# A change to a kernel

A Trainium2 kernel in raw Bass. Each change is traced through the code before it is run; then its result is given, and at the end why.

## The inputs

From the reference program:

~~~python
kernel_name = 'mk_decoder_preln_d1_seqx_r2_0d7545'
~~~

The reference program's inputs, by name, type and shape:

~~~text
x: float32 [16, 256, 512]
ctx_1024: float32 [16, 256, 512]
fside_BxSxS2_0: float32 [16, 256, 256]
L0_attn_Wr: float32 [1024, 512]
L0_attn_br: float32 [1024]
L0_attn_Wk: float32 [1024, 512]
L0_attn_bk: float32 [1024]
L0_attn_Wv: float32 [1024, 512]
L0_attn_bv: float32 [1024]
L0_attn_Wo: float32 [512, 1024]
L0_attn_bo: float32 [512]
L0_attn_time_decay: float32 [1024]
L0_attn_U: float32 [1024]
L0_xattn_Wq: float32 [512, 512]
L0_xattn_bq: float32 [512]
L0_xattn_Wk: float32 [512, 512]
L0_xattn_bk: float32 [512]
L0_xattn_Wv: float32 [512, 512]
L0_xattn_bv: float32 [512]
L0_xattn_Wo: float32 [512, 512]
L0_xattn_bo: float32 [512]
L0_ffn_W_r: float32 [512, 512]
L0_ffn_W_k: float32 [512, 512]
L0_ffn_W_v: float32 [512, 512]
L0_ffn_mu_r: float32 [512]
L0_ffn_mu_k: float32 [512]
~~~

## The kernel

This version passes the check below. Parts that the changes do not touch are left out, as marked.

~~~python
import math
from contextlib import ExitStack
import concourse.bass as bass
from concourse import mybir
F32 = mybir.dt.float32
F32R = mybir.dt.float32r
ALU = mybir.AluOpType
ACT = mybir.ActivationFunctionType
AX = mybir.AxisListType
P = 128
B, T, C = 16, 256, 512
BT = 2
# ... lines 13 to 15 left out
KC = C // P
H = 1024
HC = H // P
# ... lines 19 to 26 left out
def wait(eng, sem, value):
    if not isinstance(value, int) or value > 0:
        eng.wait_ge(sem, value)
def over_tiles(eng, body, tail=1):
# ... lines 31 to 35 left out
def is_first(i):
    return isinstance(i, int) and i == 0
def is_last(i):
    return isinstance(i, int) and i == NT - 1
def tile_of(dram, i):
    if isinstance(i, int):
        return dram[i * BT:(i + 1) * BT].rearrange("b (h p) c -> p (b h) c", p=P)
    return dram[bass.ds(i * BT, BT)].rearrange("b (h p) c -> p (b h) c", p=P)
def three(pe, out, pairs, before=None):
# ... lines 45 to 52 left out
def fold(pe, sh, a, b, banks, chunks, before=None):
    for e in chunks:
# ... lines 55 to 57 left out
        for j in (1, 0, 3, 2):
            if e == 0 and before:
                before(j)
            cols = slice(j * P, (j + 1) * P)
# ... lines 62 to 66 left out
class Shared:
    def __init__(self, nc, ctx):
        def sb(name, shape):
            return ctx.enter_context(nc.sbuf_tensor(name, shape, F32))
# ... lines 71 to 85 left out
        self.id_sb = sb("ident_sb", [P, P])
        self.xin, self.xres = sb("xin", [P, SUB, C]), sb("xres", [P, SUB, C])
        self.bcol = sb("bcol", [P, 3, KC])
        self.out_row = sb("out_row", [P, C])
        self.mu_sb = sb("mu_sb", [P, 2, KC])
        self.stats, self.mv = sb("stats", [P, SUB, 6]), sb("mv", [P, SUB, 2])
        self.rstd, self.half, self.eps = sb("rstd", [P, SUB]), sb("half", [P, SUB]), sb("eps", [P, SUB])
# ... lines 93 to 95 left out
        self.fold_hi = {m: self.slot(f"b_{m}_hi", F32R, j) for m, j in (("wq", 12), ("wk", 13), ("wv", 10), ("wo", 11))}
        self.fold_lo = {m: self.slot(f"b_{m}_lo", F32R, 2 * j) for j, m in enumerate(("wq", "wk", "wv", "wo"))}
        self.fold_high, self.wq_rest, self.wk_rest, self.fold_done, self.bias_left = (
            ctx.enter_context(nc.semaphore(n)) for n in ("fold_high", "wq_rest", "wk_rest", "fold_done", "bias_left"))
        self.qb = sb("qb", [P, KC])
        self.k_or_row = sb("k_or_row", [P, BT * (T + 2)])
        self.rk_row = self.k_or_row[:, 0:C]
        self.bqk = sb("bqk", [P, 1])
        self.bwide = self.slot("bwide", F32, 8)
# ... lines 105 to 108 left out
        self.x2_in = ctx.enter_context(nc.semaphore("x2_in"))
    def slot(self, name, dt, j, n=1):
        return self.nc.alloc_sbuf_tensor_at(name, [P, n * KC, C], dt,
                                             offset=self.slot_base + j * KC * C * 4)
def attention_pass(nc, sh, x, w_kvr, wo_t, cols, bo_b, trem, scanmask, ident, x1, cross):
    with ExitStack() as ctx:
        def sb(name, shape, dt=F32):
            return ctx.enter_context(nc.sbuf_tensor("a_" + name, shape, dt))
        def sem(name):
            return ctx.enter_context(nc.semaphore("a_" + name))
# ... lines 119 to 125 stand in the diff
        xt_lo = (sh.slot("a_xt_lo", F32R, 13), sb("xu_lo", [P, KC, N], F32R))
        bo_sb, trem_sb, mask_sb = sb("bo", [P, C]), sb("trem", [P, T]), sb("mask", [P, BT * (T + 1)])
        col = sb("col", [P, 5, HC])
        nbr, buk, negw = (sb(n, [P, HC]) for n in ("nbr", "buk", "negw"))
        shift, nmr = sb("shift", [P, 1]), sb("nmr", [P, SUB])
        eu, euv, yy = (sb(n, [P, BT, T]) for n in ("eu", "euv", "yy"))
        ee, ss, sv = (sb(n, [P, BT * (T + 1)]) for n in ("ee", "ss", "sv"))
        y_hi, y_lo = sb("y_hi", [P, 2, N], F32R), sb("y_lo", [P, 2, N], F32R)
# ... lines 134 to 136 left out
        flat = lambda a: a[:, :, :].rearrange("p b t -> p (b t)")
        ps = {m: sh.bank[j][:, :].rearrange("p (b t) -> p b t", b=BT) for j, m in enumerate(WM)}
        work, acc = sh.bank[3], sh.bank[4:]
        work3 = work[:, :].rearrange("p (b t) -> p b t", b=BT)
        def turn_bank(i, k):
# ... lines 142 to 148 stand in the diff
        mixed = {m: sem("mixed_" + m) for m in WM}
        edge_k, edge_v = sem("edge_k"), sem("edge_v")
        eu_exp, e_exp, r_exp, ln_done, rc_done, yhi_done, xhi_done, whi_done, normed = (
            sem(n) for n in ("eu_exp", "e_exp", "r_exp", "ln_done", "rc_done", "yhi_done", "xhi_done", "whi_done",
                             "normed"))
        arg_done, eu_clip, e_clip, ev_done, euv_done, s_scan, sv_scan, t_done, d_done, q_done, rd_done, y_done = (
            sem(n) for n in ("arg_done", "eu_clip", "e_clip", "ev_done", "euv_done", "s_scan", "sv_scan", "t_done",
                             "d_done", "q_done", "rd_done", "y_done"))
        xlo_done, st_done, mv_done, res_done, setup = (
            sem(n) for n in ("xlo_done", "st_done", "mv_done", "res_done", "setup"))
        bwide_done, dots_done = sem("bwide_done"), sem("dots_done")
        b_done, a_done, ylo_done, veps_done, nmean_done, rstd_made, rstd_done, bo_added, consts_set = (
# ... lines 161 to 174 stand in the diff
                body(i, 1)
                body(i + 1, 0)
            body(NT - 1, 1)
        block = ctx.enter_context(nc.Block())
        @block.sync
# ... lines 180 to 198 stand in the diff
                sp.wait_ge(res_done, i * SUB)
                sp.dma_start(tile_of(x1, i - 1), xres[:, :, :]).then_inc(stored, 16)
                sp.wait_ge(stored, i * 16)
                sp.dma_start(xres[:, :, :], tile_of(x, i)).then_inc(res_in, 16)
            for i in (NT - 1, NT):
                sp.wait_ge(res_done, i * SUB)
                sp.dma_start(tile_of(x1, i - 1), xres[:, :, :]).then_inc(stored, 16)
                if i < NT:
                    sp.wait_ge(stored, i * 16)
                    sp.dma_start(xres[:, :, :], tile_of(x, i)).then_inc(res_in, 16)
                    for m in WM:
                        sp.wait_ge(proj[m], i * HC + KC)
                    for m in ("wq", "wk", "wv", "wo"):
                        sp.dma_start(sh.fold_raw[m][:, :, :], cross[m]).then_inc(sh.fold_in, 16)
                    sp.wait_ge(turned, NT * KC)
                    sp.dma_start(xin[:, :, :], tile_of(x1, 0)).then_inc(sh.x1_in, 16)
# ... lines 215 to 217 left out
        def _(pe):
            te = nc.tensor
            def turn(i, k):
                wait(pe, normed, i * SUB + SUB)
                if not is_first(i):
                    wait(pe, xlo_done, i * KC + k)
                    wait(pe, y_done, (i - 1) * HC + 3 + k)
                for s in range(SUB):
                    last = te.transpose(turn_bank(i, k)[:, s * P:(s + 1) * P], xin[:, s, k * P:(k + 1) * P],
                                        id_sb[:, :])
                last.then_inc(turned, 1)
# ... lines 229 to 231 left out
            def project(m, i, par, c):
                g = i * HC + c
                def split(k):
                    wait(pe, xlo_done, i * KC + k + 1)
                if is_first(i):
                    pe.wait_ge(wlo_done[m], c + 1)
                wait(pe, {"k": arg_done, "v": ev_done, "r": d_done}[m], g)
                three(te, flat(ps[m]), [operands(m, par, c, k) for k in range(KC)],
                      split if c == 0 and m == "k" else None).then_inc(proj[m], 1)
            def output(i, c):
                g = i * HC + c
                if is_first(i):
                    pe.wait_ge(wlo_done["o"], c + 1)
# ... lines 245 to 262 left out
            raw = sh.fold_raw
            pe.wait_ge(consts_in, 16 * NCONST)
            for k in range(KC):
                turn(0, k)
            def body(i, par):
                for c in range(HC):
# ... lines 269 to 272 left out
                    if is_last(i) and c == HC - 1:
# ... lines 274 to 276 left out
                        bias_product(sh.bank[0][:, :], lambda e: wide(2, e),
                                     lambda e: raw["wk"][:, e, :]).then_inc(sh.bias_folded, 1)
                    if c >= LAG:
                        output(i, c - LAG)
                    elif not is_first(i):
                        output(i - 1, HC + c - LAG)
            in_pairs(pe, body)
            pe.wait_ge(ev_done, LAST)
            bias_product(sh.bank[1][:, :], lambda e: wide(0, e),
                         lambda e: raw["wq"][:, e, :]).then_inc(sh.bias_folded, 1)
            output(NT - 1, HC - 2)
            pe.wait_ge(dots_done, 1 + KC)
            one = mask_sb[:, 1:2]
            te.matmul(sh.bank[0][:, 0:1], wide(3, 0), one, start=True, stop=True).then_inc(sh.bias_folded, 1)
            pe.wait_ge(d_done, LAST)
            bias_product(sh.bank[2][:, :], lambda e: wide(1, e),
                         lambda e: raw["wo"][:, e, :]).then_inc(sh.bias_folded, 1)
# ... lines 294 to 298 left out
            fold(te, sh, "wq", "wk", sh.bank, (0,), bank_left)
            output(NT - 1, HC - 1)
            fold(te, sh, "wq", "wk", sh.bank, range(1, KC)).then_inc(sh.fold_done, 1)
        @block.scalar
        def _(act):
# ... lines 304 to 311 stand in the diff
                sc.activation(xin[:, s, :], xin[:, s, :], ACT.Identity, bias=nmr[:, s:s + 1],
                              scale=rstd[:, s:s + 1]).then_inc(normed, 1)
            def xt_high(i, par, k):
                wait(act, turned, i * KC + k + 1)
                if not is_first(i):
                    wait(act, proj["r"], (i - 1) * HC)
                sc.activation(xt_hi[par][:, k, :], turn_bank(i, k)[:, :], ACT.Copy).then_inc(xhi_done, 1)
            def leave(m, g):
# ... lines 320 to 328 left out
                sc.activation(u3[:, :, 1:], ps[m][:, :, :], ACT.Copy, scale=MIX[m]).then_inc(left[m], 1)
            def edge(m, g, done):
                act.wait_ge(mixed[m], g + 1)
                sc.activation(ps[m][:, :, T - 1:T], u3[:, :, T - 1:T], ACT.Copy).then_inc(done, 1)
            def exp_u(g, c):
# ... lines 334 to 336 left out
                sc.activation(eu[:, :, :], ps["k"][:, :, :], ACT.Exp, bias=buk[:, c:c + 1]).then_inc(eu_exp, 1)
            def exp_e(g, c):
                act.wait_ge(arg_done, g + 1)
                sc.activation(ee3[:, :, 1:], ee3[:, :, 1:], ACT.Exp, bias=col[:, 1, c:c + 1]).then_inc(e_exp, 1)
            def exp_r(g, c):
                act.wait_ge(mixed["r"], g + 1)
                sc.activation(ps["r"][:, :, 0:T - 1], ps["r"][:, :, 0:T - 1], ACT.Exp, bias=nbr[:, c:c + 1],
                              scale=-1.0).then_inc(r_exp, 1)
                sc.activation(ps["r"][:, :, T - 1:T], u3[:, :, T - 1:T], ACT.Exp, bias=nbr[:, c:c + 1],
                              scale=-1.0).then_inc(r_exp, 1)
            def log_d(g, evicted):
# ... lines 348 to 350 left out
                sc.activation(work3[:, :, :], ss3[:, :, 0:T], ACT.Ln, scale=2.0 ** -LN_SHIFT).then_inc(ln_done, 1)
            def first_reciprocal(g):
                act.wait_ge(ln_done, g + 1)
                sc.activation(work3[:, :, :], work3[:, :, :], ACT.Exp, scale=-1.0,
                              bias=shift[:, 0:1]).then_inc(rc_done, 1)
            def y_high(g, c):
                act.wait_ge(y_done, g + 1)
                wait(act, wo_done, g - 1)
                sc.activation(y_hi[:, c % 2, :], flat(yy), ACT.Copy).then_inc(yhi_done, 1)
            for s in range(SUB):
                normalise(0, s)
            for n in range(4):
# ... lines 363 to 368 stand in the diff
                for c in range(HC):
# ... lines 370 to 378 stand in the diff
                    edge("k", g, edge_k)
                    exp_u(g, c)
                    leave("v", g)
                    exp_e(g, c)
                    if back:
# ... lines 384 to 389 stand in the diff
                    exp_r(g, c)
                    k = c - 3
                    if 0 <= k < KC and ahead:
                        xt_high(i + 1, 1 - par, k)
                        log_d(g, (i + 1) * KC + k + 1)
                    else:
                        log_d(g, 0)
            def fold_split_high(e, a, b):
                for m in (a, b):
                    sc.activation(sh.fold_hi[m][:, e, :], sh.fold_raw[m][:, e, :], ACT.Copy).then_inc(sh.fold_high, 1)
# ... lines 400 to 404 left out
            y_high(LAST - 1, HC - 1)
            act.wait_ge(proj["r"], LAST)
            for e in range(KC):
                fold_split_high(e, "wv", "wo")
        @block.vector
        def _(dve):
# ... lines 411 to 417 stand in the diff
                ve.tensor_tensor(xt_lo[par][:, k, :], turn_bank(i, k)[:, :], xt_hi[par][:, k, :].bitcast(F32),
                                 ALU.subtract).then_inc(xlo_done, 1)
            def mix(m, g):
                dve.wait_ge(left[m], g + 1)
                ve.scalar_tensor_tensor(out=ps[m][:, :, 0:T - 1], in0=ps[m][:, :, 1:T], scalar=1.0 - MIX[m],
                                        in1=u3[:, :, 0:T - 1], op0=ALU.mult, op1=ALU.add).then_inc(mixed[m], 1)
            def decayed(g, c):
                dve.wait_ge(eu_exp, g + 1)
                ve.scalar_tensor_tensor(out=ee3[:, :, 1:],
                                        in0=trem_sb[:, :].unsqueeze(1).to_broadcast([P, BT, T]),
# ... lines 428 to 433 left out
            def scan_e(g):
                dve.wait_ge(e_clip, g + 1)
                ve.tensor_tensor_scan(ss[:, :], mask_sb[:, :], ee[:, :], 0.0, ALU.mult, ALU.add).then_inc(s_scan, 1)
            def weigh(g, c):
                dve.wait_ge(edge_v, g + 1)
                wait(dve, a_done, g)
                ve.scalar_tensor_tensor(out=euv[:, :, :], in0=ps["v"][:, :, :], scalar=col[:, 2, c:c + 1],
                                        in1=eu[:, :, :], op0=ALU.add, op1=ALU.mult).then_inc(euv_done, 1)
                dve.wait_ge(s_scan, g + 1)
                ve.scalar_tensor_tensor(out=ee3[:, :, 1:], in0=ps["v"][:, :, :], scalar=col[:, 2, c:c + 1],
                                        in1=ee3[:, :, 1:], op0=ALU.add, op1=ALU.mult).then_inc(ev_done, 1)
            def scan_ev(g):
                dve.wait_ge(ev_done, g + 1)
                ve.tensor_tensor_scan(sv[:, :], mask_sb[:, :], ee[:, :], 0.0, ALU.mult, ALU.add).then_inc(sv_scan, 1)
# ... lines 448 to 466 left out
            def statistics(i, s):
                if is_first(i):
                    dve.wait_ge(x0_in[s], 16)
                elif s == 0:
                    dve.wait_ge(x_in, i * 16)
                ve.bn_stats(stats[:, s, :], xin[:, s, :]).then_inc(st_done, 1)
# ... lines 473 to 475 left out
            def residual(i, subs):
                if 0 in subs:
                    wait(dve, wo_done, i * HC + HC)
                    wait(dve, bo_added, i + 1)
                for s in subs:
                    ve.tensor_tensor(xres[:, s, :], xres[:, s, :], acc[s][:, :], ALU.subtract).then_inc(res_done, 1)
# ... lines 482 to 484 left out
                statistics(0, s)
            dve.wait_ge(st_done, SUB)
            aggregate(0)
            dve.wait_ge(consts_in, 16 * NCONST)
# ... lines 489 to 496 stand in the diff
                dve.wait_ge(proj["v"], (NT - 1) * HC + KC)
                for j, b in enumerate((1, 2, 0)):
                    ve.tensor_copy(sh.bwide[:, j, :].rearrange("p (k r) -> p k r", k=KC),
                                   sh.bcol[:, b, :].unsqueeze(2).to_broadcast([P, KC, P])
                                   ).then_inc(bwide_done, 1)
                ve.tensor_tensor_reduce(out=sh.bwide[:, 3, C - KC:], in0=sh.bcol[:, 0, :],
# ... lines 503 to 505 left out
                ve.tensor_copy(sh.bwide[:, 3, 0:P], sh.bqk[:, 0:1].to_broadcast([P, P])
                               ).then_inc(bwide_done, 1)
            def body(i, par):
                for c in range(HC):
# ... lines 510 to 518 stand in the diff
                    decayed(g, c)
                    if back:
# ... lines 521 to 528 stand in the diff
                    weigh(g, c)
                    mix("r", g)
                    scan_ev(g)
                    one_plus(g)
# ... lines 533 to 538 stand in the diff
                    if c == 1:
                        if ahead:
                            dve.wait_ge(st_done, (i + 1) * SUB + SUB)
                        if not is_first(i):
                            residual(i - 1, (0, 1))
                        if ahead:
                            aggregate(i + 1)
                    if is_last(i) and c == HC - 2:
# ... lines 547 to 553 left out
            for c in range(KC):
                dve.wait_ge(dots_done, c + 1)
                ve.tensor_tensor_reduce(out=sh.bwide[:, 3, P:2 * P], in0=sh.bank[0][:, c * P:(c + 1) * P],
                                        in1=id_sb[:, :], scale=1.0, scalar=0.0, op0=ALU.mult, op1=ALU.add,
# ... lines 558 to 575 left out
        def _(pool):
            gp = nc.gpsimd
            def rstd_of(i):
                wait(pool, mv_done, i * SUB + SUB)
                wait(pool, normed, i * SUB)
                gp.tensor_tensor(rstd[:, :], mv[:, :, 1], eps[:, :], ALU.add).then_inc(veps_done, 1)
                gp.tensor_scalar(nmr[:, :], mv[:, :, 0], -1.0, None, ALU.mult).then_inc(nmean_done, 1)
                pool.wait_ge(veps_done, i + 1)
                gp.tensor_tensor(rstd[:, :], rstd[:, :], half[:, :], ALU.pow).then_inc(rstd_made, 1)
                pool.wait_ge(nmean_done, i + 1)
                pool.wait_ge(rstd_made, i + 1)
# ... lines 587 to 593 stand in the diff
                pool.wait_ge(s_scan, g + 1)
                gp.tensor_tensor(ss3[:, :, 0:T], ss3[:, :, 0:T], eu[:, :, :], ALU.add).then_inc(b_done, 1)
            def above(g):
                pool.wait_ge(euv_done, g + 1)
                pool.wait_ge(sv_scan, g + 1)
                gp.tensor_tensor(sv3[:, :, 0:T], sv3[:, :, 0:T], euv[:, :, :], ALU.add).then_inc(a_done, 1)
            def y_rest(g, c):
                pool.wait_ge(yhi_done, g + 1)
                gp.tensor_tensor(y_lo[:, c % 2, :], flat(yy), y_hi[:, c % 2, :].bitcast(F32),
# ... lines 603 to 609 stand in the diff
                    last.then_inc(bo_added, 1)
            gp.memset(half[:, :], -0.5).then_inc(consts_set, 1)
            gp.memset(shift[:, :], -LN_SHIFT * math.log(2.0)).then_inc(consts_set, 1)
# ... lines 613 to 633 stand in the diff
                        add_bias(i, (c - HC + SUB,))
                if is_first(i):
                    add_bias(i, range(SUB))
            def fold_split_rest(m, e):
                pool.wait_ge(sh.fold_high, 2 * KC * (m == "wo") + 2 * e + 2)
                gp.tensor_tensor(sh.fold_lo[m][:, e, :], sh.fold_raw[m][:, e, :], sh.fold_hi[m][:, e, :].bitcast(F32),
# ... lines 640 to 643 left out
            y_rest(LAST - 1, HC - 1)
# ... lines 645 to 647 left out
            for e in range(KC):
                fold_split_rest("wo", e)
def cross_pass(nc, sh, x1, ctx_in, ctx_t, fside, x2, ffn):
    with ExitStack() as ctx:
        def sb(name, shape, dt=F32):
            return ctx.enter_context(nc.sbuf_tensor("b_" + name, shape, dt))
        def sem(name):
            return ctx.enter_context(nc.semaphore("b_" + name))
        SCALE = 1.0 / math.sqrt(32.0)
        m_hi, m_lo, l_hi, l_lo, xt_hi, xt_lo = (
            sh.slot("b_" + n, F32R, j) for n, j in (("m_hi", 1), ("m_lo", 3), ("l_hi", 5), ("l_lo", 7),
                                                    ("xt_hi", 10), ("xt_lo", 11)))
        ct, cx = sh.slot("b_ct", F32, 8), sh.slot("b_cx", F32, 9)
        out_row, id_sb, xin, xres, stats, mv, rstd, half, eps = (
            sh.out_row, sh.id_sb, sh.xin, sh.xres, sh.stats, sh.mv, sh.rstd, sh.half, sh.eps)
        qb, rk_row, bqk = sh.qb, sh.rk_row, sh.bqk
        row_product = sb("row_product", [P, C])
        q_hi, q_lo = sh.slot("b_q_hi", F32R, 12), sh.slot("b_q_lo", F32R, 13)
        ct_hi, ct_lo = sb("ct_hi", [P, KC, N], F32R), sb("ct_lo", [P, KC, N], F32R)
# ... lines 667 to 673 left out
        x_in, res_in, cx_in, ct_in, fs_in = (sem(n) for n in ("x_in", "res_in", "cx_in", "ct_in", "fs_in"))
        stored = sh.x2_stored
        fold_done, fold_left = sh.fold_done, sem("fold_left")
        turned, q_proj, sc_done, pt_done, pc_done, out_done = (
            sem(n) for n in ("turned", "q_proj", "sc_done", "pt_done", "pc_done", "out_done"))
        xhi_done, qhi_done, exp_done, pthi_done, pchi_done, cxhi_done, cthi_done, mlhi_done = (
            sem(n) for n in ("xhi_done", "qhi_done", "exp_done", "pthi_done", "pchi_done", "cxhi_done", "cthi_done",
                             "mlhi_done"))
        xlo_done, qlo_done, sc_left, mx_done, nb_done, rinv_done, ptlo_done, pclo_done, res_done = (
            sem(n) for n in ("xlo_done", "qlo_done", "sc_left", "mx_done", "nb_done", "rinv_done", "ptlo_done",
                             "pclo_done", "res_done"))
        st_done, mv_done, normed, rq_made, rq_moved = (
            sem(n) for n in ("st_done", "mv_done", "normed", "rq_made", "rq_moved"))
        veps_done, rstd_done, bo_added, cxlo_done, ctlo_done = (
            sem(n) for n in ("veps_done", "rstd_done", "bo_added", "cxlo_done", "ctlo_done"))
        fwhi_done = sem("fwhi_done")
# ... lines 690 to 704 left out
        def _(sp):
            sp.dma_start(ct[:, :, :], ct_view(0)).then_inc(ct_in, 16)
            sp.dma_start(fs[:, :, :], fs_view(0)).then_inc(fs_in, 16)
            sp.dma_start(cx[:, :, :], tile_of(ctx_in, 0)).then_inc(cx_in, 16)
            sp.wait_ge(sh.x1_stored, 16 * NT)
            sp.dma_start(xres[:, :, :], tile_of(x1, 0)).then_inc(res_in, 16)
            sp.wait_ge(turned, KC)
            sp.wait_ge(rq_made, SUB)
            sp.dma_start(xin[:, :, :], tile_of(x1, 1)).then_inc(x_in, 16)
            sp.wait_ge(turned, 2 * KC)
            sp.wait_ge(rq_made, 2 * SUB)
            sp.dma_start(xin[:, :, :], tile_of(x1, 2)).then_inc(x_in, 16)
# ... lines 717 to 722 left out
            def body(i):
                more = not is_last(i)
                if more:
                    sp.wait_ge(cxlo_done, (i + 1) * SUB)
                    sp.dma_start(cx[:, :, :], tile_of(ctx_in, i + 1)).then_inc(cx_in, 16)
                    sp.wait_ge(sc_left, i * SUB + SUB)
                    sp.dma_start(fs[:, :, :], fs_view(i + 1)).then_inc(fs_in, 16)
                if not isinstance(i, int) or i <= NT - 3:
# ... lines 731 to 733 left out
                    sp.wait_ge(turned, i * KC + 3 * KC)
                    if isinstance(i, int) and i == NT - 3:
                        sp.dma_start(xin[:, :, :], tile_of(x2, 0)).then_inc(sh.x2_in, 16)
                    else:
                        sp.dma_start(xin[:, :, :], tile_of(x1, i + 3)).then_inc(x_in, 16)
                if is_last(i):
                    sp.wait_ge(sh.ffn_turned, KC)
                    sp.dma_start(xin[:, :, :], tile_of(x2, 1)).then_inc(sh.x2_in, 16)
                sp.wait_ge(res_done, i * SUB + SUB)
                sp.dma_start(tile_of(x2, i), xres[:, :, :]).then_inc(stored, 16)
                if more:
                    sp.wait_ge(stored, i * 16 + 16)
                    sp.dma_start(xres[:, :, :], tile_of(x1, i + 1)).then_inc(res_in, 16)
            over_tiles(sp, body, 3)
        @block.tensor
        def _(pe):
# ... lines 750 to 752 left out
            def turn(i, k):
# ... lines 754 to 764 left out
                last.then_inc(turned, 1)
# ... lines 766 to 781 left out
            def query(i, c):
                early = isinstance(i, int) and i < 2
                def split(k):
# ... lines 785 to 793 left out
                three(te, bank[c % 2][:, :],
                      [((cut(m_hi, k, c), cut(m_lo, k, c)), (xt_hi[:, k, :], xt_lo[:, k, :]))
                       for k in range(KC)], split if c == 0 and early else None).then_inc(q_proj, 1)
            def scores(i, s):
                def split(k):
# ... lines 799 to 810 left out
                three(te, bank[s][:, 0:T],
                      [((cut(q_hi, k, s), cut(q_lo, k, s)), (ct_hi[:, k, keys], ct_lo[:, k, keys]))
                       for k in range(KC)], split if s == 0 and is_first(i) else None).then_inc(sc_done, 1)
# ... lines 814 to 856 left out
            fold(te, sh, "wv", "wo", acc, (KC - 1,)).then_inc(fold_done, 1)
# ... lines 858 to 893 left out
        def _(act):
            sc = nc.scalar
            def x_high(i, k):
                wait(act, turned, i * KC + k + 1)
                sc.activation(xt_hi[:, k, :], turn_bank(i, k)[:, :], ACT.Copy).then_inc(xhi_done, 1)
            def q_high(i, c):
                wait(act, q_proj, i * KC + c + 1)
                sc.activation(q_hi[:, c, :], bank[c % 2][:, :], ACT.Identity, bias=qb[:, c:c + 1]).then_inc(qhi_done, 1)
            def context_high(i, k):
                wait(act, ct_in, i * 16 + 16)
                wait(act, sc_done, i * SUB)
                sc.activation(ct_hi[:, k, :], ct[:, k, :], ACT.Copy).then_inc(cthi_done, 1)
            def context_high2(i, s):
                wait(act, cx_in, i * 16 + 16)
                wait(act, pc_done, i * KC)
                sc.activation(cx_hi[:, s, :], cx[:, s, :], ACT.Copy).then_inc(cxhi_done, 1)
            def ffn_high(m, k):
# ... lines 911 to 913 left out
                sc.activation(ffn_slots(m)[0][:, k, :], ffn_slots(m)[1][:, k, :], ACT.Copy).then_inc(fwhi_done, 1)
# ... lines 915 to 920 left out
            def probs_high(i, b):
                wait(act, pt_done, i * BT + b + 1)
                sc.activation(pt_hi[:, b, :], bank[2 + b][:, :], ACT.Copy).then_inc(pthi_done, 1)
            def pc_high(i, c):
                wait(act, pc_done, i * KC + c + 1)
                sc.activation(pc_hi[:, c, :], bank[c % 2][:, :], ACT.Copy).then_inc(pchi_done, 1)
            def leave_ffn(k):
# ... lines 928 to 930 left out
                sc.activation(sh.xt[:, k, :, 1:], bank[2 + k % 2][:, :].rearrange("p (b t) -> p b t", b=BT),
                              ACT.Copy).then_inc(sh.xt_left, 1)
            def mixed_high_ffn(k):
                act.wait_ge(sh.r_mixed, k + 1)
                act.wait_ge(sc_done, NT * SUB)
                sc.activation(sh.mr_hi[:, k, :], sh.mixed["r"][:, k, :], ACT.Copy).then_inc(sh.r_high, 1)
            def fold_high(n):
                act.wait_ge(fold_done, n // KC + 1)
                dst = (m_hi, l_hi)[n // KC][:, n % KC, :]
                sc.activation(dst, sh.bank[n][:, :], ACT.Copy).then_inc(mlhi_done, 1)
# ... lines 941 to 992 left out
        def _(dve):
            ve = nc.vector
            def rest(out, src, high, done):
                ve.tensor_tensor(out, src, high.bitcast(F32), ALU.subtract).then_inc(done, 1)
# ... lines 997 to 1028 left out
            def residual(i):
# ... lines 1030 to 1032 left out
                for s in range(SUB):
                    ve.scalar_tensor_tensor(out=xres[:, s, :], in0=acc[s][:, :], scalar=rinv[:, s:s + 1],
                                            in1=xres[:, s, :], op0=ALU.mult, op1=ALU.add).then_inc(res_done, 1)
            def statistics(i, subs=range(SUB)):
# ... lines 1037 to 1042 left out
                else:
                    wait(dve, x_in, i * 16)
                for s in subs:
                    ve.bn_stats(stats[:, s, :], xin[:, s, :]).then_inc(st_done, 1)
# ... lines 1047 to 1155 left out
            for s in range(SUB):
                ve.bn_stats(stats[:, s, :], xin[:, s, :]).then_inc(sh.ffn_stats, 1)
        @block.gpsimd
        def _(pool):
            gp = nc.gpsimd
            def rstd_of(i):
                wait(pool, mv_done, i * SUB + SUB)
                wait(pool, normed, i * SUB)
                gp.tensor_tensor(rstd[:, :], mv[:, :, 1], eps[:, :], ALU.add).then_inc(veps_done, 1)
                wait(pool, veps_done, i + 1)
                gp.tensor_tensor(rstd[:, :], rstd[:, :], half[:, :], ALU.pow).then_inc(rstd_done, 1)
# ... lines 1167 to 1180 left out
            def add_bias(i):
                wait(pool, res_in, i * 16 + 16)
# ... lines 1183 to 1194 left out
            def body(i):
# ... lines 1196 to 1200 left out
                if not is_last(i):
                    for s in range(SUB):
                        context_rest2(i + 1, s)
                    if isinstance(i, int) and i == NT - TAIL:
# ... lines 1205 to 1209 left out
                        gp.memset(sh.xt[:, :, :, 0:1], 0.0).then_inc(sh.margin, 1)
            over_tiles(pool, body, TAIL)
def ffn_pass(nc, sh, x2, x3):
    with ExitStack() as ctx:
        def sb(name, shape, dt=F32):
            return ctx.enter_context(nc.sbuf_tensor("c_" + name, shape, dt))
        def sem(name):
            return ctx.enter_context(nc.semaphore("c_" + name))
        WM = "rkv"
        w_hi, w_lo = sh.ffn_hi, sh.ffn_lo
        mu_sb, id_sb, xin, xres, stats, mv, rstd, half, eps = (
# ... lines 1221 to 1229 left out
        x_in, res_in, stored = sh.x2_in, sem("res_in"), sem("stored")
        turned, r_proj, k_proj, v_done = sh.ffn_turned, sh.r_proj, sem("k_proj"), sem("v_done")
        xt_left = sh.xt_left
        e_exp, ln_done, rc_done, relu_done, square_done, khi_done, klo_done = (
            sem(n) for n in ("e_exp", "ln_done", "rc_done", "relu_done", "square_done", "khi_done", "klo_done"))
        diffed = sh.diffed
        mix_done = {"r": sh.r_mixed, "k": sem("mix_done_k")}
        mhi_done = {"r": sh.r_high, "k": sem("mhi_done_k")}
        mlo_done = {"r": sh.r_rest, "k": sem("mlo_done_k")}
        capped, rd_done, newton, gated, res_done, odd_res = (
            sem(n) for n in ("capped", "rd_done", "newton", "gated", "res_done", "odd_res"))
        st_done = sh.ffn_stats
        mv_done, normed, veps_done, rstd_done = (sem(n) for n in ("mv_done", "normed", "veps_done", "rstd_done"))
# ... lines 1243 to 1245 left out
        def _(sp):
            sp.wait_ge(sh.x2_stored, 16 * NT)
            sp.dma_start(xres[:, :, :], tile_of(x2, 0)).then_inc(res_in, 16)
            def body(i):
                if not isinstance(i, int) or i < NT - TAIL:
                    sp.wait_ge(turned, i * KC + 2 * KC)
                    sp.dma_start(xin[:, :, :], tile_of(x2, i + 2)).then_inc(x_in, 16)
                if is_last(i):
                    for s in range(SUB):
# ... lines 1255 to 1258 left out
                        sp.dma_start(tile_of(x3, i)[:, s:s + 1, :], xres[:, s:s + 1, :]).then_inc(stored, 16)
                    sp.wait_ge(stored, (NT - 1 + SUB) * 16)
                else:
                    sp.wait_ge(res_done, i * SUB + SUB)
                    sp.dma_start(tile_of(x3, i), xres[:, :, :]).then_inc(stored, 16)
                    sp.wait_ge(stored, i * 16 + 16)
                    sp.dma_start(xres[:, :, :], tile_of(x2, i + 1)).then_inc(res_in, 16)
            over_tiles(sp, body, TAIL)
        @block.tensor
        def _(pe):
# ... lines 1269 to 1271 left out
            def turn(i, k):
# ... lines 1273 to 1277 left out
                last.then_inc(turned, 1)
# ... lines 1279 to 1288 left out
            def key(i, c):
                def split(k):
# ... lines 1291 to 1295 left out
                three(te, bank[c % 2][:, :],
                      [((cut(w_hi["k"], k, c), cut(w_lo["k"], k, c)), (m_hi["k"][:, k, :], m_lo["k"][:, k, :]))
                       for k in range(KC)], split if c == 0 else None).then_inc(k_proj, 1)
# ... lines 1299 to 1326 left out
        def _(act):
            sc = nc.scalar
            def leave(i, k):
                wait(act, turned, i * KC + k + 1)
                for m in "rk":
                    wait(act, mix_done[m], (i - 1) * KC + k + 1)
                sc.activation(xt[:, k, :, 1:], seqs(bank[2 + k % 2][:, :]), ACT.Copy).then_inc(xt_left, 1)
            def mixed_high(m, i, k):
# ... lines 1335 to 1337 left out
                sc.activation(m_hi[m][:, k, :], mixed[m][:, k, :], ACT.Copy).then_inc(mhi_done[m], 1)
            def exp_r(i, s):
                wait(act, capped, i * SUB + s + 1)
                sc.activation(gate[:, s, :], gate[:, s, :], ACT.Exp, scale=-1.0).then_inc(e_exp, 1)
            def first_reciprocal(i, s):
                wait(act, e_exp, i * SUB + s + 1)
                wait(act, res_done, (i - 1) * SUB + s + 1)
                sc.activation(grec[:, s, :], gate[:, s, :], ACT.Ln, bias=1.0).then_inc(ln_done, 1)
                wait(act, ln_done, i * SUB + s + 1)
                sc.activation(grec[:, s, :], grec[:, s, :], ACT.Exp, scale=-1.0).then_inc(rc_done, 1)
            def relu_square(i, c):
# ... lines 1349 to 1351 left out
                sc.activation(ka[:, c % 2, :], bank[c % 2][:, :], ACT.Relu).then_inc(relu_done, 1)
                wait(act, relu_done, g + 1)
                sc.activation(ka[:, c % 2, :], ka[:, c % 2, :], ACT.Square).then_inc(square_done, 1)
# ... lines 1355 to 1357 left out
                sc.activation(k_hi[:, c, :], ka[:, c % 2, :], ACT.Copy).then_inc(khi_done, 1)
# ... lines 1359 to 1463 left out
        def _(pool):
            gp = nc.gpsimd
# ... lines 1466 to 1504 left out
        sh = Shared(nc, ctx)
# ... lines 1506 to 1556 left out
~~~

## The check

Each version is built for the chip and then run in the instruction-level simulator with its race detector on. The run must end, and the outputs must be finite and agree with the reference within bounds. A version can fail by a data race, a semaphore race, a deadlock, NaN or inf, wrong values, a read of memory that it has not written, or a refusal by the build. The simulator fills memory that was never written with NaN and refuses most reads of bytes that still belong to an earlier tile.

## Change 1, to the kernel above

~~~diff
--- before.py
+++ after.py
@@ -119,7 +119,12 @@
         WM = "kvr"
         w_hi = {m: sh.slot(f"a_w{m}_hi", F32R, 2 * j, 2) for j, m in enumerate(WM)}
         w_lo = {m: sh.slot(f"a_w{m}_lo", F32R, 6 + 2 * j, 2) for j, m in enumerate(WM)}
-        wo_hi, wo_lo = sb("wo_hi", [P, HC, C], F32R), sb("wo_lo", [P, HC, C], F32R)
+        w_raw = {m: sh.slot(f"a_w{m}_raw", F32, 6 + 2 * j, 2) for j, m in enumerate(WM)}
+        wo_base = -(-nc.sbuf_base // 32) * 32
+        sb("wo", [P, 2, HC, C])
+        wo_hi = nc.alloc_sbuf_tensor_at("a_wo_hi", [P, HC, C], F32R, offset=wo_base)
+        wo_lo = nc.alloc_sbuf_tensor_at("a_wo_lo", [P, HC, C], F32R, offset=wo_base + HC * C * 4)
+        wo_raw = nc.alloc_sbuf_tensor_at("a_wo_raw", [P, HC, C], F32, offset=wo_base + HC * C * 4)
         xin, xres, id_sb, stats, mv, rstd, half, eps = (
             sh.xin, sh.xres, sh.id_sb, sh.stats, sh.mv, sh.rstd, sh.half, sh.eps)
         xt_hi = (sh.slot("a_xt_hi", F32R, 12), sb("xu_hi", [P, KC, N], F32R))
@@ -142,7 +147,7 @@
             return acc[k] if is_first(i) else work
         consts_in, x_in, res_in, stored = sem("consts_in"), sem("x_in"), sem("res_in"), sh.x1_stored
         x0_in = [sem(f"x0_in{s}") for s in range(SUB)]
-        stage_in = [sem(f"stage_in{j}") for j in range(4)]
+        chunks_in = [sem(f"chunks_in{j}") for j in range(4)]
         proj = {m: sem("proj_" + m) for m in WM}
         wo_done, turned = sem("wo_done"), sem("turned")
         left = {m: sem("left_" + m) for m in WM}
@@ -161,14 +166,22 @@
             sem(n) for n in ("b_done", "a_done", "ylo_done", "veps_done", "nmean_done", "rstd_made", "rstd_done",
                              "bo_added", "consts_set"))
         wlo_done = {m: sem("wlo_done_" + m) for m in "kvro"}
-        NCONST = 5
-        STAGED = 4 * HC
+        NCONST = 4
+        AHEAD = 2
         LAST = NT * HC
         def piece(n):
             c, m = divmod(n, 4)
             if m == 3:
                 return wo_t[c], wo_hi[:, c, :], wo_lo[:, c, :]
             return w_kvr[WM[m]][c], w_hi[WM[m]][:, c, :], w_lo[WM[m]][:, c, :]
+        def raw(n):
+            c, m = divmod(n, 4)
+            return (wo_raw if m == 3 else w_raw[WM[m]])[:, c, :]
+        def group(c):
+            return c if c < 2 else 2 if c < 4 else 3
+        def wait_piece(eng, n):
+            j = group(n // 4)
+            eng.wait_ge(chunks_in[j], 64 * (1, 1, 2, 4)[j])
         def in_pairs(eng, body):
             body(0, 0)
             with eng.Fori(1, NT - 1, 2) as i:
@@ -180,19 +193,15 @@
         def _(sp):
             for s in range(SUB):
                 sp.dma_start(xin[:, s:s + 1, :], tile_of(x, 0)[:, s:s + 1, :]).then_inc(x0_in[s], 16)
-            for dst, src in ((col[:, :, :], cols), (trem_sb[:, :], trem), (mask_sb[:, :], scanmask),
-                             (id_sb[:, :], ident), (bo_sb[:, :], bo_b)):
+            for dst, src in ((id_sb[:, :], ident), (col[:, :, :], cols), (trem_sb[:, :], trem),
+                             (mask_sb[:, :], scanmask)):
                 sp.dma_start(dst, src).then_inc(consts_in, 16)
-            for n in range(STAGED):
-                if n >= 4:
-                    sp.wait_ge(wlo_done["kvro"[n % 4]], n // 4)
-                sp.dma_start(xres[:, n % 4, :], piece(n)[0]).then_inc(stage_in[n % 4], 16)
-                if n == 7:
-                    sp.wait_ge(turned, KC)
-                    sp.dma_start(xin[:, :, :], tile_of(x, 1)).then_inc(x_in, 16)
-            for m in "kvro":
-                sp.wait_ge(wlo_done[m], HC)
+            for n in range(4 * HC):
+                sp.dma_start(raw(n), piece(n)[0]).then_inc(chunks_in[group(n // 4)], 16)
+            sp.dma_start(bo_sb[:, :], bo_b).then_inc(res_in, 16)
             sp.dma_start(xres[:, :, :], tile_of(x, 0)).then_inc(res_in, 16)
+            sp.wait_ge(turned, KC)
+            sp.dma_start(xin[:, :, :], tile_of(x, 1)).then_inc(x_in, 16)
             with sp.Fori(1, NT - 1) as i:
                 sp.wait_ge(turned, i * KC + KC)
                 sp.dma_start(xin[:, :, :], tile_of(x, i + 1)).then_inc(x_in, 16)
@@ -304,8 +313,8 @@
             sc = nc.scalar
             sc.preload_act_table_set(TABLES)
             def split_high(n):
-                act.wait_ge(stage_in[n % 4], 16 * (n // 4 + 1))
-                sc.activation(piece(n)[1], xres[:, n % 4, :], ACT.Copy).then_inc(whi_done, 1)
+                wait_piece(act, n)
+                sc.activation(piece(n)[1], raw(n), ACT.Copy).then_inc(whi_done, 1)
             def normalise(i, s):
                 if s == 0:
                     act.wait_ge(rstd_done, i + 1)
@@ -363,6 +372,8 @@
                 split_high(n)
             for k in range(KC):
                 xt_high(0, 0, k)
+            for n in range(4, 4 * AHEAD):
+                split_high(n)
             act.wait_ge(setup, 4)
             act.wait_ge(consts_set, 3)
             def body(i, par):
@@ -370,9 +381,6 @@
                     g = i * HC + c
                     back = c > 0 or not is_first(i)
                     ahead = not is_last(i)
-                    if is_first(i) and c < HC - 1:
-                        for m in range(4):
-                            split_high(4 * (c + 1) + m)
                     leave("k", g)
                     if back:
                         first_reciprocal(g - 1)
@@ -384,6 +392,9 @@
                         y_high(g - 1, (c - 1) % HC)
                     edge("v", g, edge_v)
                     leave("r", g)
+                    if is_first(i) and c < HC - AHEAD:
+                        for m in range(4):
+                            split_high(4 * (c + AHEAD) + m)
                     if c == 2 and ahead:
                         for s in range(SUB):
                             normalise(i + 1, s)
@@ -411,7 +422,7 @@
             ve = nc.vector
             def split_rest(n):
                 dve.wait_ge(whi_done, n + 1)
-                ve.tensor_tensor(piece(n)[2], xres[:, n % 4, :], piece(n)[1].bitcast(F32),
+                ve.tensor_tensor(piece(n)[2], raw(n), piece(n)[1].bitcast(F32),
                                  ALU.subtract).then_inc(wlo_done["kvro"[n % 4]], 1)
             def xt_rest(i, par, k):
                 wait(dve, xhi_done, i * KC + k + 1)
@@ -489,8 +500,10 @@
             ve.tensor_scalar(nbr[:, :], col[:, 0, :], -1.0, None, ALU.mult).then_inc(setup, 1)
             ve.tensor_tensor(buk[:, :], col[:, 1, :], col[:, 4, :], ALU.add).then_inc(setup, 1)
             ve.tensor_scalar(negw[:, :], col[:, 3, :], 0.0, -1.0, ALU.max, ALU.mult).then_inc(setup, 1)
+            split_rest(0)
             for k in range(KC):
                 xt_rest(0, 0, k)
+            split_rest(4)
             dve.wait_ge(setup, 4)
             def wide_biases():
                 dve.wait_ge(sh.bias_in, 32)
@@ -510,9 +523,6 @@
                     g = i * HC + c
                     back = c > 0 or not is_first(i)
                     ahead = not is_last(i)
-                    split = is_first(i) and c < HC - 1
-                    if split:
-                        split_rest(4 * (c + 1))
                     mix("k", g)
                     if back:
                         quotient(g - 1)
@@ -521,8 +531,6 @@
                         refine(g - 1)
                     if c == 2 and not is_first(i):
                         residual(i - 1, (2, 3))
-                    if split:
-                        split_rest(4 * (c + 1) + 3)
                     mix("v", g)
                     clip(g)
                     scan_e(g)
@@ -533,6 +541,8 @@
                     if 3 <= c < 3 + KC and ahead:
                         xt_rest(i + 1, 1 - par, c - 3)
                     denominator(g)
+                    if is_first(i) and c < HC - AHEAD:
+                        split_rest(4 * (c + AHEAD))
                     if c < 2 and ahead:
                         statistics(i + 1, 2 * c)
                         statistics(i + 1, 2 * c + 1)
@@ -587,7 +597,7 @@
                 gp.tensor_tensor(nmr[:, :], nmr[:, :], rstd[:, :], ALU.mult).then_inc(rstd_done, 1)
             def split_rest(n):
                 pool.wait_ge(whi_done, n + 1)
-                gp.tensor_tensor(piece(n)[2], xres[:, n % 4, :], piece(n)[1].bitcast(F32),
+                gp.tensor_tensor(piece(n)[2], raw(n), piece(n)[1].bitcast(F32),
                                  ALU.subtract).then_inc(wlo_done["kvro"[n % 4]], 1)
             def below(g):
                 pool.wait_ge(eu_clip, g + 1)
@@ -603,7 +613,7 @@
                                  ALU.subtract).then_inc(ylo_done, 1)
             def add_bias(i, subs):
                 if 0 in subs:
-                    pool.wait_ge(res_in, i * 16 + 16)
+                    pool.wait_ge(res_in, i * 16 + 32)
                 for s in subs:
                     last = gp.tensor_tensor(xres[:, s, :], xres[:, s, :], bo_sb[:, :], ALU.add)
                 if SUB - 1 in subs:
@@ -613,21 +623,19 @@
             gp.memset(eps[:, :], LN_EPS).then_inc(consts_set, 1)
             pool.wait_ge(consts_set, 3)
             rstd_of(0)
-            for n in range(4):
-                split_rest(n)
-            pool.wait_ge(consts_in, 16 * NCONST)
+            for n in range(1, 4 * AHEAD):
+                if n % 4:
+                    split_rest(n)
             def body(i, par):
                 for c in range(HC):
                     g = i * HC + c
-                    split = is_first(i) and c < HC - 1
-                    if split:
-                        split_rest(4 * (c + 1) + 1)
                     below(g)
                     above(g)
                     if c > 0 or not is_first(i):
                         y_rest(g - 1, (c - 1) % HC)
-                    if split:
-                        split_rest(4 * (c + 1) + 2)
+                    if is_first(i) and c < HC - AHEAD:
+                        for m in range(1, 4):
+                            split_rest(4 * (c + AHEAD) + m)
                     if c == 1 and not is_last(i):
                         rstd_of(i + 1)
                     if c >= HC - SUB and not is_first(i):
~~~

### Trace

**Step 1. The hunks.**
- Setup: `w_raw` takes slots 6, 8 and 10 (two each). One `a_wo` tensor is followed by `wo_hi`, `wo_lo` and `wo_raw` at fixed offsets.
- Semaphores: `stage_in` becomes `chunks_in`, still four.
- Helpers: `NCONST` 5 to 4, `AHEAD = 2`, new `raw`, `group`, `wait_piece`.
- SP: four constants, 32 unthrottled weight loads, `bo_sb` on `res_in`, then `xres`, then `xin` tile 1.
- ACT: `split_high` reads `raw(n)`. Pieces 4 to 7 go in the prologue and later ones after `leave("r", g)`.
- DVE: takes pieces with m = 0 only, in new places.
- Pool: takes m = 1, 2, 3, drops its `consts_in` wait, and waits for `res_in` at `i * 16 + 32`.

**Step 2. Do the raw views lie exactly on the low halves?** One slot is KC*C*4 = 8192 bytes, so two hold [8, 512] fp32, 16384 bytes. `w_raw` and `w_lo` both use `6 + 2 * j`: k at 6-7, v at 8-9, r at 10-11. `w_hi` is at 0-5, and `xt_hi` and `xt_lo` are at 12 and 13. Row c of raw covers the same bytes as row c of lo and touches no high half. For wo, `sb("wo", [P, 2, HC, C])` reserves 32768 bytes. High covers 0 to 16383 from `wo_base`, and low and raw cover 16384 to 32767. The base is rounded to 32 before the allocation. Whether the allocator rounds in the same way is not printed; the old pair took the same 32768 bytes, so no growth appears.

**Step 3. Is the raw data overwritten before its high half is taken?** `split_rest(n)` waits for `whi_done >= n + 1`. ACT issues pieces 0-3, then 4-7, then in body c = 0 pieces 8-11, up to c = 5 with 28-31. That order is n order, and the ScalarE queue is strict FIFO, with the increment on each activation. A count of n + 1 thus means piece n is finished. The subtract reads `raw(n)` and writes `piece(n)[2]` at identical addresses, one step, equal 4-byte elements. A partial overlap would be dangerous in a two-port mode, but this is `tensor_tensor`, which has no such mode, and the overlap is exact. On Pool each core touches only its own partitions, at the same offsets. The operands are all SBUF, so each engine may access them.

**Step 4. Does every piece arrive before ACT reads it?** c = 0 uses semaphore 0 and 64; c = 1 uses semaphore 1 and 64; c = 2, 3 use semaphore 2 and 128; c = 4 to 7 use semaphore 3 and 256. Each c sends four DMAs of 16, giving 64, 64, 128 and 256. Every wait asks for the complete total. The Trainium skill's DMA page warns that an intermediate count on a semaphore shared by in-flight DMAs does not tell which data landed; no wait here uses an intermediate count, so no different set of increments can meet one.

**Step 5. Are all low halves made once and counted correctly?** DVE does 0, 4, then `4 * (c + 2)` for c = 0..5: 8 to 28. Pool does 1, 2, 3, 5, 6, 7, then 9-11 up to 29-31. That is 32 pieces. `wlo_done["k"]` is incremented by DVE alone and the others by Pool alone, each to 8, in c order. PE waits for `wlo_done[m] >= c + 1` in both `project` and `output`. That implies the high half too, since the subtract waited for it.

**Step 6. Can the new places deadlock?** Prologue: ACT normalises, splits 0-3 on DMA alone, does `xt_high` after PE's turn, then splits 4-7. DVE `split_rest(0)` needs count 1, before any `xt_high`; `split_rest(4)` needs 5, and ACT's `xt_high` does not need it. Pool has already made `rstd_of(0)`. PE's turn needs `normed` and `consts_in` 64.

Body c = 0: `leave("r", 0)` needs the r projection of chunk 0, already split. ACT then splits 8-11 and goes on to `exp_r`. DVE reaches `split_rest(8)` after `denominator(0)`, whose ACT producer lies behind the splits; these wait only for DMA. Pool has no `y_rest` at c = 0 and waits for count 10 and above.

Body c = 1: Pool splits 13-15 before `rstd_of(1)`. ACT made those high halves at c = 1, and `normalise(1, s)` is at c = 2 after its own splits of 16-19. Those splits need nothing from Pool. The middle trip c = 3 makes chunk 5, and c = 5 makes chunk 7, two trips ahead of PE. No cycle shows.

**Step 7. What did the removed SP waits protect?** The old waits for `wlo_done` protected `xres` as staging. Now the first access to `xres` is its tile 0 load, so nothing earlier needs protection. `xin` tile 1 still waits for `turned >= KC`. Turning follows `normed`, which follows the statistics, so overwriting `xin` is safe. DVE's statistics for tile 1 wait for `x_in` at 16. SP reaches that load without needing the body.

**Step 8. Does the shared `res_in` fail?** The bias row gives 16 and `xres` tile 0 gives 16; `add_bias(0)` waits for 32, both complete. The tile 1 load is issued after the store, after `res_done`, which follows `bo_added`, so it cannot supply the first 32. Tile 1 waits for 48 and gets 16+16+16. The last index asks for (NT-1)*16+32, equal to NT+1 DMAs. The only printed waiter is `add_bias`.

**Step 9. Who still needs the constants?** PE and DVE wait for `16 * NCONST` = 64, which now covers id, col, trem and mask. ACT gets `col` through `setup >= 4`, made after DVE's wait. The fourth `setup` increment is in left-out lines and is untouched by the diff. Of the constants, Pool's printed work uses its own memsets and `bo_sb`; the last is closed by `res_in`. The removed wait leaves no printed constant read open.

**Step 10. Late reuse of the slots.** The fold loads wait for `proj[m] >= i * HC + KC` at the last tile, and `bwide` in slot 8 waits for the v projection. PE's first-tile waits put the Pool and DVE raw reads before those projections. The name `raw = sh.fold_raw` is local to the tensor function, where the new `raw(n)` is not called in printed lines.

**Step 11. Weighing.** No fault was found. The riskiest access is the in-place low half over freshly loaded raw bytes, closed by `whi_done >= n + 1` and `wait_piece`. What stays uncertain is the allocator's rounding for `wo_base` and how the builder regards F32 and F32R views of one place, on which the Trainium skill does not say anything. The forecast is a pass.

Verdict before the run: it passes the check (chance of passing: 84 in 100).

### Result

The version passed the check. It also gave the right result on a Trainium2 chip.

## Why change 1 passed

A near version failed with a semaphore race:

~~~text
SemaphoreRace: DVE (I-3491) increments semaphore 193:a_wlo_done_k from 1 to 2 and is not ordered after PE (I-220)'s wait for it >= 1, which can be met by Pool (I-4836) (incremented it to 1) and also by this update: on hardware the wait may pass after either.
~~~

From that version to this one (the hunks that bear on the fault; 4 others are left out):

~~~diff
--- before.py
+++ after.py
@@ -505,4 +501,5 @@
             ve.tensor_tensor(buk[:, :], col[:, 1, :], col[:, 4, :], ALU.add).then_inc(setup, 1)
             ve.tensor_scalar(negw[:, :], col[:, 3, :], 0.0, -1.0, ALU.max, ALU.mult).then_inc(setup, 1)
+            split_rest(0)
             for k in range(KC):
                 xt_rest(0, 0, k)
@@ -627,9 +624,7 @@
             pool.wait_ge(consts_set, 3)
             rstd_of(0)
-            for n in range(4):
-                split_rest(n)
-            for n in range(5, 4 * AHEAD):
-                split_rest(n)
-            pool.wait_ge(bo_in, 16)
+            for n in range(1, 4 * AHEAD):
+                if n % 4:
+                    split_rest(n)
             def body(i, par):
                 for c in range(HC):
~~~

The tempting break is the counter `wlo_done`, once the SP waits on it are gone. The message names the rule: a wait for a count must not be meetable by a later increment from another engine that is ordered neither after the wait nor after the increments that the wait counts.

In the near version Pool ran `for n in range(4): split_rest(n)`. It therefore took `a_wlo_done_k` from 0 to 1 with piece 0, while DVE took it to 2 with `split_rest(4)`. DVE waited only for `whi_done >= 5`, an ACT count that does not include Pool's subtract. PE's `wait_ge(wlo_done[m], c + 1)` with c = 0 could thus pass on chunk 1's increment while chunk 0's low half was unfinished.

Here `split_rest(0)` stands in DVE's prologue, and Pool's loop starts at 1 and skips piece 4 with `if n % 4:`. DVE alone makes 0, 4, 8 to 28, so all 8 increments of k come from one queue in chunk order. Pool alone increments v, r and o.

The kernel before the change also split k between Pool (piece 0) and DVE (piece 4). There `sp.wait_ge(wlo_done["kvro"[n % 4]], n // 4)` held the load of piece 4 until Pool's increment, and ACT and DVE followed that load. This change removes that wait.

The trace in hindsight. The forecast was right. Step 5 decided it: "`wlo_done["k"]` is incremented by DVE alone and the others by Pool alone", recounted as 8 pieces on DVE and 24 on Pool. Step 7 is incomplete: it treats the removed SP waits as protection for `xres` and does not list the ordering they gave to the two engines that then incremented k. Step 11 names the in-place low half as the riskiest access and passes over this counter. The pass settles the doubts on `wo_base` and on overlaid F32 and F32R views for this build. Step 2 left the allocator's rounding open, and step 9 relied on an unseen fourth `setup` increment.

To carry over. When a change removes waits on a counter and moves work between engines, list who makes each increment of that counter; if two engines do and a wait uses an intermediate count, find what orders the later increment after the earlier one, or after the wait that counts only the earlier one.
